# A change to a kernel

A Trainium2 kernel in raw Bass. Each change is traced through the code before it is run; then its result is given, and at the end why.

## The inputs

The reference program's inputs, by name, type and shape:

~~~text
x: float32 [8, 256, 256]
cond_64: float32 [8, 64]
fside_16xSxS_0: float32 [16, 256, 256]
mask_BxS_bk0: bool [8, 256]
L0_cond_wt: float32 [8, 256]
L0_cond_wg: float32 [8, 64]
L0_cond_w_gate: float32 [8, 256, 128]
L0_cond_w_up: float32 [8, 256, 128]
L0_cond_w_down: float32 [8, 128, 256]
L0_cond_sw_gate: float32 [256, 256]
L0_cond_sw_up: float32 [256, 256]
L0_cond_sw_down: float32 [256, 256]
L0_ffn_Wg: float32 [256, 8]
L0_ffn_bg: float32 [8]
L0_ffn_W1: float32 [8, 256, 512]
L0_ffn_b1: float32 [8, 512]
L0_ffn_W2: float32 [8, 512, 256]
L0_ffn_b2: float32 [8, 256]
L1_cond_g_in: float32 [256]
L1_cond_null_attn_bias: float32 [16]
L1_cond_Wq: float32 [256, 1024]
L1_cond_Wkv: float32 [256, 128]
L1_cond_Wo: float32 [1024, 256]
L1_cond_g_out: float32 [256]
L1_ffn_gate_w: float32 [16, 256]
L1_ffn_expert_bias: float32 [16]
L1_ffn_w1: float32 [16, 128, 256]
L1_ffn_b1: float32 [16, 128]
L1_ffn_w2: float32 [16, 256, 128]
L1_ffn_b2: float32 [16, 256]
L1_ffn_w3: float32 [16, 128, 256]
L1_ffn_b3: float32 [16, 128]
L1_ffn_sw1: float32 [256, 256]
L1_ffn_sb1: float32 [256]
L1_ffn_sw2: float32 [256, 256]
L1_ffn_sb2: float32 [256]
L1_ffn_sw3: float32 [256, 256]
L1_ffn_sb3: float32 [256]
~~~

## The kernel

This version passes the check below. Parts that the changes do not touch are left out, as marked.

~~~python
from contextlib import ExitStack
import concourse.bass as bass
from concourse import mybir
F32 = mybir.dt.float32
F16 = mybir.dt.float16
I32 = mybir.dt.int32
U32 = mybir.dt.uint32
U8 = mybir.dt.uint8
ALU = mybir.AluOpType
ACT = mybir.ActivationFunctionType
AX_X = mybir.AxisListType.X
P = 128
BATCH, SEQ, DIM = 8, 256, 256
TOKENS = BATCH * SEQ
TT = TOKENS // P
KD = DIM // P
PAIRS = 2 * TOKENS
RING = 4
ROWS = 8
PAIR = 2
DEEP = 3
ROWS_DEEP = 2 * PAIR * DEEP
HEADS, DH = 16, 64
QT = SEQ // P
KEYS0, KEYS1 = 1 + P, 1 + SEQ
KEYS = KEYS0 + KEYS1
# ... lines 27 to 29 left out
NPAIR = HEADS // 2
QUAD = 4
CHUNKS = 2
UNITS = CHUNKS * TT // QUAD
KEPT = 4
ZROW = DIM + 8
# ... lines 36 to 39 left out
def live(s0, off, n):
    return not isinstance(s0, int) or 0 <= s0 + off < n
def wait(eng, sem, value):
    if not isinstance(value, int) or value > 0:
        eng.wait_ge(sem, value)
def steps(eng, n, body, lead, lag, first=RING, by=RING):
# ... lines 46 to 57 left out
    def __init__(self, sem, name, depth=RING, part_of=None):
# ... lines 59 to 67 left out
        self.before = list(ring.count)
# ... lines 69 to 71 left out
        self.after = list(ring.count)
# ... lines 73 to 106 left out
class Shared:
    def __init__(self, sem, name, kept, per_quad, x_of, hT, parts, w_in, w_out, b_in):
# ... lines 109 to 112 left out
        self.h_leaky = sem(f"{name}_h_leaky") if b_in is None else None
# ... lines 114 to 118 left out
    def gated_after(self, i):
        return self.parts_after(i) if self.b_in is None else 2 * KEPT + i + 1
class Attention:
    def __init__(self, sem, loads):
# ... lines 123 to 132 left out
        self.kT_fixed = sem("c_kT_fixed")
# ... lines 134 to 139 left out
        self.v_ready = sem("c_v_ready")
        self.qr_mm = sem("c_qr_mm")
        self.qr_ready = sem("c_qr_ready")
        self.s_mm = sem("c_s_mm")
        self.mask_ready = sem("c_mask_ready")
        self.bm_ready = sem("c_bm_ready")
# ... lines 146 to 152 stand in the diff
        self.o_ready = sem("c_o_ready")
        self.wo_mm = sem("c_wo_mm")
        self.out_raw = sem("c_out_raw")
# ... lines 156 to 158 left out
def build(nc, io):
    ctx = ExitStack()
    with ctx:
        def sb(name, shape, dt=F32):
            return ctx.enter_context(nc.sbuf_tensor(name, shape, dt))
        def sem(name):
            return ctx.enter_context(nc.semaphore(name))
        def carve(region, sizes):
            at, parts = 0, []
            for n in sizes:
                parts.append(region[:, at:at + n])
                at += n
            return parts
        x2 = sb("x2", [P, TT, DIM])
        acc = sb("acc", [P, TT, DIM])
        region_ac = sb("region_ac", [P, 10784])
        region_bd = sb("region_bd", [P, 22534])
        work = sb("work", [P, 8752])
        a_gu, a_down, a_sgu, a_sdown = carve(region_ac, [4096, 2048, 1024, 512])
# ... lines 178 to 182 left out
        a_wr = region_bd[:, 0:DEEP * PAIR * 2 * KD * P].rearrange("p (r n) -> p r n", r=DEEP * PAIR)
        a_hT = region_bd[:, 20480:20480 + 2 * CHUNKS * QUAD * P]
        a_parts = region_bd[:, 14400:14400 + KEPT * 2 * QUAD * P]
        c_wq, c_wkk, c_wvv, c_wo, c_bias = carve(region_ac, [2048, 256, 256, 2048, HEADS * KEYS])
        c_wq = c_wq.rearrange("p (k n) -> p k n", k=KD)
        c_wkk = c_wkk.rearrange("p (k n) -> p k n", k=KD)
        c_wvv = c_wvv.rearrange("p (k n) -> p k n", k=KD)
        c_wo = c_wo.rearrange("p (j n) -> p j n", j=NPAIR)
        c_bias = c_bias.rearrange("p (h n) -> p h n", h=HEADS)
        b_w1, b_w2, b_b1, b_b2 = carve(region_bd, [RING * 1024, 8192, 32, 2048])
        b_w1 = b_w1.rearrange("p (r n) -> p r n", r=RING)
# ... lines 194 to 201 stand in the diff
        d_s2 = d_s2.rearrange("p (k n) -> p k n", k=2)
        d_b13 = d_b13.rearrange("p (j e) -> p j e", j=2)
        d_stage, d_tmp = carve(d_wr, [2 * 2 * QT * ZROW, 960])
# ... lines 205 to 207 left out
        t_raw, t_key, t_tmp, t_oh, t_top, t_den, t_pos, t_dest, t_cmp, t_cnt, t_val, t_row = carve(
# ... lines 209 to 212 left out
        d_wr = d_wr.rearrange("p (r n) -> p r n", r=DEEP * PAIR)
        d_b2 = d_b2.rearrange("p (e n) -> p e n", e=16)
        d_free, d_hT, d_parts = carve(region_ac, [KD * TOKENS, 2 * CHUNKS * QUAD * P, KEPT * 2 * QUAD * P])
        rows, inner, ys, gat = carve(work, [ROWS_DEEP * DIM, 2560, RING * DIM, 2048])
# ... lines 217 to 220 left out
        b_xT, b_hT = carve(inner, [512, 2048])
        xT, hT = carve(inner, [DEEP * PAIR * DIM, RING * PAIR * P])
        logitsT = hT.rearrange("p (r n) -> p r n", r=2)
        xT = xT.rearrange("p (r i k n) -> p r i k n", r=DEEP, i=PAIR, k=KD)
        hT = hT.rearrange("p (r i n) -> p r i n", r=RING, i=PAIR)
# ... lines 226 to 229 left out
        rt_lg, rt_key, rt_tmp, rt_oh1, rt_oh2, rt_sc, rt_pos, rt_small = carve(gat, [256] * 8)
        eq_tile = ys[:, 0:768].bitcast(F16)
        eq_row = work[:, 0:TT * P].bitcast(F16).rearrange("p (k n) -> p k n", k=2 * TT)
        ys = ys.rearrange("p (r n) -> p r n", r=RING)
# ... lines 234 to 245 stand in the diff
        c_p = c_p.rearrange("p (r n) -> p r n", r=2)
        c_pT = c_pT.rearrange("p (r n) -> p r n", r=2)
        c_oT = c_oT.rearrange("p (r n) -> p r n", r=2)
        c_min = c_small[:, 0:4].rearrange("p (o i) -> p o i", o=2)
        c_sum = c_small[:, 4:12].rearrange("p (r o i) -> p r o i", r=2, o=2)
        c_rec = c_small[:, 12:16].rearrange("p (o i) -> p o i", o=2)
# ... lines 252 to 266 left out
        ident = sb("ident", [P, P])
# ... lines 268 to 287 left out
        d_sb2 = sb("d_sb2", [P, DIM])
        g_out = sb("g_out", [P, DIM])
        nvb = sb("nvb", [P, DH])
# ... lines 291 to 293 left out
        mask8 = sb("mask8", [P, BATCH, SEQ], U8)
# ... lines 295 to 301 left out
        psX = ctx.enter_context(nc.psum_tensor("psX", [P, 512], F32))
        psH = ctx.enter_context(nc.psum_tensor("psH", [P, 2, 512], F32))
        psHT = ctx.enter_context(nc.psum_tensor("psHT", [P, 2, 512], F32))
        psY = ctx.enter_context(nc.psum_tensor("psY", [P, 512], F32))
        psL = ctx.enter_context(nc.psum_tensor("psL", [P, 512], F32))
        psM = ctx.enter_context(nc.psum_tensor("psM", [P, 512], F32))
        router_x = [b[:, 0:DIM].rearrange("p (k n) -> p k n", k=KD) for b in (psX, psY)]
        pair_x = [b.rearrange("p (i k n) -> p i k n", i=PAIR, k=KD) for b in (psX[:, :], psL[:, :], psHT[:, 0, :])]
        pair_h = [b.rearrange("p (i j n) -> p i j n", i=PAIR, j=2) for b in (psH[:, 0, :], psH[:, 1, :], psHT[:, 1, :])]
        pair_y = [b.rearrange("p (i n) -> p i n", i=PAIR) for b in (psY[:, :], psM[:, :])]
        ffn_x = [b[:, 0:DIM].rearrange("p (k n) -> p k n", k=KD) for b in (psX, psL)]
        ffn_h = [psH[:, 0, :], psH[:, 1, :], psHT[:, 0, :], psHT[:, 1, :]]
        quad_x = [b[:, 0:DIM].rearrange("p (k n) -> p k n", k=KD) for b in (psX, psY, psHT[:, 0, :], psHT[:, 1, :])]
        shared_y = [b[:, 0:DIM] for b in (psX, psY)]
        last_y = [b[:, 0:DIM] for b in (psX, psY, psL, psM)]
        ffn_y = [b[:, 0:DIM] for b in (psY, psM)]
        rows_x = psX[:, :].rearrange("p (k i n) -> p k i n", k=KD, i=QT)
        keys_x = psX[:, 0:SEQ]
        values_x = psX[:, SEQ:512].rearrange("p (i n) -> p i n", i=QT)
        y0_dram = nc.dram_tensor("y0_scratch", [TOKENS, DIM], F32, kind="Internal").ap()
# ... lines 322 to 346 left out
        def slot_rows(f, off):
            ring = d_rows if f.name == "df" else rows
            return ring[:, off % len(f.loaded.sems), 0:DIM]
        def rows_landed(f, s0, off):
            return f.loaded.sems[off % len(f.loaded.sems)], done_dmas(f.loaded, s0, off)
        def stage(name, experts, src, loads, eps):
            s = Stage(sem, name, experts, src, 16 * loads, eps)
            s.pair_dram = nc.dram_tensor(f"{name}_pairs", [PAIRS + s.NT * P, DIM], F32, kind="Internal").ap() if name != "a" else None
            s.slot_dram = nc.dram_tensor(f"{name}_slots", [s.NT * P, DIM], F32, kind="Internal").ap() if name == "a" else None
            s.slots_stored = {"a": lambda: Use(slots_stored, (s.NT + 1) // PAIR), "b": lambda: Use(results_moved, s.NT), "d": lambda: None}[name]()
# ... lines 357 to 361 left out
        def ffn(name, n, hw, hk, kind, st, w_in, w_out, b_in, b_out):
            f = Ffn(sem, name, n, hw, hk, kind, st, w_in, w_out, b_in, b_out)
            f.loaded = Use(rows_gathered_deep if kind == "leaky" else rows_gathered, n) if kind != "silu" else None
            f.outs = n if kind == "gelu" else (n + 1) // PAIR
# ... lines 366 to 370 left out
        fA = ffn("af", A.NT, 256, 1, "leaky", st=A,
                 w_in=lambda j, k, t: a_wr[:, t % (DEEP * PAIR), k * 2 * P + j * P:k * 2 * P + (j + 1) * P],
                 w_out=lambda j, e: one(a_down, e), b_in=None, b_out=None)
        fB = ffn("bf", B.NT, 512, 4, "gelu", st=B,
                 w_in=lambda j, k, r: b_w1[:, r, (k * 4 + j) * P:(k * 4 + j + 1) * P],
                 w_out=lambda j, e: b_w2[:, bass.ds(e, 1), j, :].rearrange("p o n -> p (o n)"),
                 b_in=lambda e: one(b_b1, e).unsqueeze(2).to_broadcast([P, 4, P]), b_out=lambda e: one(b_b2, e))
# ... lines 378 to 418 left out
        def pe_router_quads(pe, st, w):
            def turn_back(q):
                pe.wait_ge(logitsT_ready, q + 1)
                for t in range(QUAD * q, QUAD * q + QUAD):
                    at = (t % QUAD) * P
# ... lines 424 to 462 left out
        def pe_shared_in(pe, sh, i):
# ... lines 464 to 469 left out
            for n, bank in enumerate((psH, psHT)):
                at = (n * CHUNKS + c) * P
# ... lines 472 to 536 left out
        def act_shared_keep(act, sh, i):
            c = i % CHUNKS
            act.wait_ge(sh.h_mm, i + 1)
            for n, bank in enumerate((psH, psHT)):
                part = sh.parts[:, i, n, :]
                if sh.b_in is None:
                    nc.scalar.copy(part, bank[:, c, :]).then_inc(sh.part_ready, 1)
# ... lines 544 to 546 left out
        def act_shared_silu(act, sh, i):
            if i == 0:
                act.wait_ge(sh.part_ready, 2 * KEPT)
            part = sh.parts[:, i, 0, :]
            nc.scalar.activation(part, part, ACT.Silu).then_inc(sh.part_ready, 1)
# ... lines 552 to 556 left out
        def act_shared_y(act, sh, q):
            for t in range(QUAD * q, QUAD * q + QUAD):
                act.wait_ge(sh.y_mm, t + 1)
                nc.scalar.copy(acc[:, t, :], shared_y[t % 2]).then_inc(sh.y_out, 1)
# ... lines 561 to 563 left out
        def act_shared_rest_a(act, sh):
            def turned(first, last):
                for t in range(first, last):
                    act.wait_ge(B.tok_turned, t + 1)
                    wait(act, B.logits_done, t - 1)
                    nc.scalar.copy(xrT[:, t % 2, :, :], router_x[t % 2]).then_inc(B.tokT_ready, 1)
# ... lines 570 to 585 left out
        def dve_shared_new(dve, sh, i):
# ... lines 587 to 589 left out
            if sh.b_in is None:
                dve.wait_ge(sh.h_ready, i - KEPT + 1)
                dve.wait_ge(sh.h_mm, i + 1)
                at = KEPT + 2 * (i - KEPT)
                nc.vector.tensor_scalar(own, gate, 0.01, None, ALU.mult).then_inc(sh.h_leaky, 1)
                dve.wait_ge(sh.h_leaky, at + 1)
                nc.vector.tensor_tensor(own, own, gate, ALU.max).then_inc(sh.h_leaky, 1)
                dve.wait_ge(sh.h_leaky, at + 2)
# ... lines 598 to 602 left out
        def pe_ffn_pairs(pe, f):
            experts = Experts(pe, f)
            def turn(p):
                wait(pe, f.xT_ready, p - DEEP + 1)
# ... lines 607 to 611 left out
            def products_in(p):
                pe.wait_ge(f.xT_ready, p + 1)
                wait(pe, f.h_ready, p - DEEP + 1)
# ... lines 615 to 677 left out
        def load_broadcast(eng, dst, name, s):
            ap = dst.rearrange("p a n -> p (a n)") if dst.ndim == 3 else dst
            eng.dma_start(ap, io[name].to_broadcast([P, io[name].shape[1]])).then_inc(s, 16)
        def act_router_quads(act, st):
            def logits(q):
# ... lines 683 to 685 left out
                nc.scalar.copy(logitsT[0:st.E, q % 2, :], psH[0:st.E, q % 2, :]).then_inc(logitsT_ready, 1)
            for t in range(TT):
                act.wait_ge(st.tok_turned, t + 1)
                nc.scalar.copy(a_xT[:, :, t * P:(t + 1) * P], quad_x[t % QUAD]).then_inc(st.tokT_ready, 1)
# ... lines 690 to 692 left out
        def act_ffn_pairs(act, f):
# ... lines 694 to 697 left out
            def place_w(p):
                wait(act, f.h_mm, p - DEEP + 1)
                for t in f.tiles(p):
                    nc.scalar.copy(f.w_ring[:, t % (DEEP * PAIR), :], f.w_of(experts.of(t))).then_inc(f.w_ready, 1)
            def copy_x(p):
                n = len(f.tiles(p))
                act.wait_ge(f.turned, p + 1)
                wait(act, f.h_mm, p - DEEP + 1)
                nc.scalar.copy(xT[:, p % DEEP, 0:n, :, :], pair_x[p % DEEP][:, 0:n, :, :]).then_inc(f.xT_ready, 1)
            def gate(p):
# ... lines 708 to 710 left out
                if f.kind == "leaky":
                    nc.scalar.mul(hT[:, p % RING, 0:n, :], pair_h[p % DEEP][:, 0:n, 0, :], 0.01).then_inc(f.h_pre, 1)
# ... lines 713 to 735 left out
        def act_ffn_b(act, f):
            experts = Experts(act, f)
            def copy_x(s0, o):
# ... lines 739 to 741 left out
                nc.scalar.copy(b_xT[:, h, :, :], ffn_x[h]).then_inc(f.xT_ready, 1)
# ... lines 743 to 782 left out
        def dve_ffn_pairs(dve, f):
# ... lines 784 to 822 left out
            def homes(p):
                for t in f.tiles(p):
                    dve.wait_ge(*rows_landed(f, 0, t))
                n, t, at = len(f.tiles(p)), PAIR * p, PAIR * p % ROWS
# ... lines 827 to 842 left out
        def dve_route(dve, st):
# ... lines 844 to 861 left out
            half = rt_small[:, 128:160]
# ... lines 863 to 885 left out
            v.tensor_tensor(sc, lg, per_token(w1), ALU.subtract).then_inc(st.exp_wanted, 1)
# ... lines 887 to 915 left out
            done(v.tensor_tensor(eq, eq, token_id1[:, :, :].rearrange("p c t -> p (c t)").unsqueeze(2).to_broadcast([P, 2 * TT, NT]),
                                 ALU.mult))
            for k in range(0, 2 * TT, QUAD):
                v.tensor_tensor(eq_row[:, k:k + QUAD, :], row_f[:, k:k + QUAD].unsqueeze(2).to_broadcast([P, QUAD, P]),
                                iota_p16[:, :].unsqueeze(1).to_broadcast([P, QUAD, P]), ALU.is_equal).then_inc(st.eqrow_ready, 1)
            dve.wait_ge(st.inv_done, 1)
            done(v.tensor_copy(inv_c[:, :, 0:NT], psL[:, 0:128].rearrange("p (c a) -> p c a", c=2)[:, :, 0:NT]))
# ... lines 923 to 927 left out
            done(v.tensor_tensor(cmp, end_e[0:1, 0:E - 1].unsqueeze(1).to_broadcast([1, NT, E - 1]),
                                 iota_t[0:1, 0:NT].unsqueeze(2).to_broadcast([1, NT, E - 1]), ALU.is_le))
# ... lines 930 to 932 left out
            if st is B:
                past = inv_c[:, 0, 0:NT]
                done(v.tensor_scalar(inv_c[:, 1, 0:NT], inv_c[:, 1, 0:NT], 0.0, float(TOKENS), ALU.is_gt, ALU.mult))
# ... lines 936 to 941 left out
            done(v.reciprocal(den, den))
# ... lines 943 to 948 left out
            done(v.reciprocal(den, den))
# ... lines 950 to 952 left out
        def act_route(act, st):
            n = TT * st.E
            act.wait_ge(st.exp_wanted, 1)
            nc.scalar.activation(rt_sc[:, 0:n], rt_sc[:, 0:n], ACT.Exp, scale=0.5 if st is A else 0.2).then_inc(st.exp_done, 1)
        def pool_gather_rows(pool, st, first, last):
            f = st.ffn
            if first == 0:
                pool.wait_ge(st.routed, 1)
                if st is B:
                    wait_dmas(pool, st.token_stored)
            for t in range(first, last):
                if st is B and t >= ROWS:
                    pool.wait_ge(f.turned, t - ROWS + 1)
                elif st is A and t >= ROWS_DEEP:
                    pool.wait_ge(f.turned, (t - ROWS_DEEP) // PAIR + 1)
# ... lines 968 to 976 left out
        def pool_scatter_results(pool, st):
            f = st.ffn
            for t in range(st.NT):
                if t % PAIR == 0:
                    pool.wait_ge(f.y_out, t // PAIR + 1)
                    pool.wait_ge(st.homed, 2 * (t // PAIR) + 2)
                pool.indirect_dma_start(out=st.pair_dram, out_offset=bass.IndirectOffsetOnAxis(ap=home[:, t:t + 1], axis=0),
                                        in_=d_ys[:, t % ROWS, :], in_offset=None).then_inc(st.slots_stored.sems[t % ROWS], 16)
        def sp_load_rows(sp, st):
# ... lines 986 to 988 left out
            at = [sp.alloc_register(f"{f.name}_start{r}") for r in range(RING)]
            for t in range(f.n):
                if t >= ROWS:
                    p = (t - ROWS) // PAIR
                    sp.wait_ge(f.turned, p + 1)
                    sp.wait_ge(st.homed, 2 * p + 2)
                sp.reg_load(at[t % RING], tile_start[0:1, t:t + 1])
                row = sp.snap(at[t % RING], min_val=0, max_val=16 * TOKENS - P)
# ... lines 997 to 1015 left out
        def pool_slots(pool, st, between=None):
            behind = ROWS + 3
            for t in range(ROWS, st.NT + behind):
# ... lines 1019 to 1022 left out
                if between is not None:
# ... lines 1024 to 1037 left out
        def sp_store_slots(sp, st):
            f, tiles = st.ffn, by_tile(st.slot_dram).rearrange("t p d -> p t d")
            for p in range(f.outs):
                n, at = len(f.tiles(p)), PAIR * (p % 2)
                sp.wait_ge(f.y_out, p + 1)
                sp.dma_start(tiles[:, PAIR * p:PAIR * p + n, :], ys[:, at:at + n, :]).then_inc(st.slots_stored.sems[p % RING], 16)
        def sp_store_tokens(sp, st, store):
            def body(s0, u):
                sp.wait_ge(st.combined, s0 + u + 1)
                store(s0, u)
            steps(sp, TT, body, 0, 0)
        C = Attention(sem, 16 * 6)
        def pe_null(pe):
            pe.wait_ge(C.kT_fixed, 2)
            for j in range(NPAIR):
# ... lines 1053 to 1070 stand in the diff
            if j == 0:
                pe.wait_ge(C.kT_ready, b + 1)
            wait(pe, C.score_ready, 2 * p)
            for i, (a, z) in enumerate(((0, KEYS0), (KEYS0, KEYS))):
                for o in range(2):
                    half = slice(DH * o, DH * o + DH)
                    last = pe.matmul(psH[:, o, a:z], c_qr[half, j % 2, i * P:(i + 1) * P], c_kT[half, 0:z - a],
                                     start=True, stop=True)
# ... lines 1079 to 1085 stand in the diff
                last.then_inc(C.p_turned, 1)
        def pe_sum(pe, p, j, b):
            for s in C.pT_ready:
# ... lines 1089 to 1099 stand in the diff
            pe.wait_ge(C.o_ready, p + 1)
            if j == 0:
                wait(pe, C.out_raw, 2 * b)
            for i in range(QT):
                last = pe.matmul(psM[:, i * DIM:(i + 1) * DIM], c_oT[:, j % 2, i * P:(i + 1) * P], c_wo[:, j, :],
                                 start=(j == 0 and i == 0), stop=(j == NPAIR - 1), skip_group_check=True)
            last.then_inc(C.wo_mm, 1)
        def pe_rows(pe, b):
            pe.wait_ge(C.xn_ready, 2 * b + 2)
            wait(pe, C.v_ready, b)
            if b >= 3:
                pe.wait_ge(D.psx_read, 2 * (b - 3) + 1)
            for i in range(QT):
                for k in range(KD):
                    last = pe.transpose(rows_x[:, k, i, :], c_xn[:, i, k * P:(k + 1) * P], ident[:, :])
            last.then_inc(C.xn_turned, 1)
        def pe_kv(pe, b, odd):
            pe.wait_ge(C.xnT_ready, 2 * b + 2)
            for k in range(KD):
                pe.matmul(keys_x, c_wkk[:, k, :], c_xnT[:, odd, k, :],
                          start=(k == 0), stop=(k == KD - 1))
            for i in range(QT):
                for k in range(KD):
                    last = pe.matmul(values_x[:, i, :], c_xnT[:, odd, k, i * P:(i + 1) * P], c_wvv[:, k, :],
                                     start=(k == 0), stop=(k == KD - 1))
            last.then_inc(C.kv_mm, 1)
        def pe_z_turn(pe, b):
# ... lines 1127 to 1130 left out
            else:
                pe.wait_ge(C.v_ready, 3)
            pe.wait_ge(D.token_ready, 4 * b + 2)
            for i in range(QT):
                for k in range(KD):
                    last = pe.transpose(rows_x[:, k, i, :], d_stage[:, b % 2, 0, i, k * P:(k + 1) * P], ident[:, :])
# ... lines 1137 to 1144 left out
        def pe_z_counts(pe, b, bank):
            pe.wait_ge(D.onehot_ready, b + 1)
            if b < BATCH - 3:
                pe.wait_ge(C.v_ready, b + 4)
# ... lines 1149 to 1154 left out
            own, earlier = oh16[:, 32 * b:32 * b + 32], prev16[:, :].unsqueeze(1).to_broadcast([P, QT, 16])
# ... lines 1156 to 1164 left out
        def pe_z_tables(pe):
            pe.wait_ge(D.dest_ready, BATCH + 1)
            for j in range(4):
                last = pe.matmul(psL[:, 48 * j:48 * j + 48], t_den[:, j:j + 1].to_broadcast([P, P]), ident[:, 0:48],
                                 start=True, stop=True)
            last.then_inc(D.prefix_done, 1)
        def pe_dispatch_end(pe):
# ... lines 1172 to 1177 left out
            pe_z_logits(pe, BATCH - 1, psL)
# ... lines 1179 to 1183 left out
        def pe_batch(pe, b, odd, first, last):
            for j in range(NPAIR):
                p = 8 * b + j
                before = not (first and j == 0)
                if before:
                    pe_sum(pe, p - 1, (j - 1) % NPAIR, b - (j == 0))
                if not (last and j == NPAIR - 1):
                    pe_scores(pe, p + 1, (j + 1) % NPAIR, b + (j + 1) // NPAIR)
# ... lines 1192 to 1201 left out
                    pe_z_turn(pe, b - 1)
                if j == 4 and not last:
                    pe_rows(pe, b + 1)
# ... lines 1205 to 1211 stand in the diff
            for b in range(BATCH):
                batch(eng, b, b % 2, b == 0, b == BATCH - 1)
        def pe_attention(pe):
# ... lines 1215 to 1217 left out
            pe_queries(pe, 0, 0, 0, 0)
            pe_queries(pe, 1, 1, 0, 0)
            pe_scores(pe, 0, 0, 0)
            batches(pe, pe_batch)
            pe_sum(pe, NPAIR * BATCH - 1, NPAIR - 1, BATCH - 1)
            pe_out(pe, NPAIR * BATCH - 1, NPAIR - 1, BATCH - 1)
        def act_rowsT(act, b, odd):
            act.wait_ge(C.xn_turned, b + 1)
            wait(act, C.kv_mm, b - 1)
            for k in range(KD):
                nc.scalar.activation(c_xnT[:, odd, k, :], rows_x[:, k, :, :].rearrange("p i n -> p (i n)"), ACT.Identity,
                                     scale=g_in[:, k:k + 1]).then_inc(C.xnT_ready, 1)
        def act_mask(act, b):
            wait(act, C.bm_ready, 16 * b)
# ... lines 1232 to 1243 stand in the diff
            for i, (a, z) in enumerate(((0, KEYS0), (KEYS0, KEYS))):
                nc.scalar.activation(c_p[:, o, a:z], c_sc[:, o, a:z], ACT.Exp, scale=-1.0,
                                     bias=c_min[:, o, i:i + 1], accum_out=c_sum[:, j % 2, o, i:i + 1]
                                     ).then_inc(C.p_ready, 1)
        def act_pT(act, p):
            act.wait_ge(C.p_turned, 2 * p + 1)
            wait(act, C.pv_mm, p)
            nc.scalar.copy(c_pT[:, 0, :], psHT[:, 0, 0:3 * P]).then_inc(C.pT_ready[0], 1)
        def act_zT(act, b):
            act.wait_ge(D.tok_turned, b + 1)
            nc.scalar.copy(acc[:, QT * b:QT * b + QT, :].rearrange("p i n -> p (i n)"), psX[:, :]).then_inc(D.tokT_ready, 1)
# ... lines 1255 to 1262 left out
            nc.scalar.activation(in_mv[:, :, 0], in_mv[:, :, 0], ACT.Silu).then_inc(D.exp_done, 1)
            act_shared_keep(act, sh, 3)
        def act_batch(act, b, odd, first, last):
# ... lines 1266 to 1279 stand in the diff
                    act_zT(act, b - 2)
                if j == 7 and last:
                    act_zT(act, b - 1)
# ... lines 1283 to 1293 stand in the diff
                row = one(x2[:, :, :], 2 * b + i)
                nc.vector.scalar_tensor_tensor(out=row, in0=c_gat[:, i, 0, :], scalar=gates[:, 0, bass.ds(2 * b + i, 1)], in1=row,
                                               op0=ALU.mult, op1=ALU.add).then_inc(B.combine_step, 1)
# ... lines 1297 to 1312 left out
        def dve_rows(dve, b):
            dve.wait_ge(C.rstd_done, b + 1)
            wait(dve, C.xn_turned, b)
            for i in range(QT):
                nc.vector.tensor_scalar(c_xn[:, i, :], one(x2[:, :, :], 2 * b + i), in_mv[:, i, 0:1], in_rstd[:, i:i + 1],
                                        ALU.subtract, ALU.mult).then_inc(C.xn_ready, 1)
        def dve_k(dve, b):
            dve.wait_ge(C.kv_mm, b + 1)
            wait(dve, C.s_mm, 8 * b)
            nc.vector.tensor_copy(c_kT[:, 1:KEYS1], keys_x).then_inc(C.kT_ready, 1)
        def dve_v(dve, b):
            dve.wait_ge(C.kv_mm, b + 1)
            wait(dve, C.pv_mm, 8 * b)
            nc.vector.scalar_tensor_tensor(out=c_v, in0=values_x[:, :, 0:DH], scalar=-float(DH) ** 0.5,
                                           in1=nvb[:, :].unsqueeze(1).to_broadcast([P, QT, DH]), op0=ALU.mult, op1=ALU.add
                                           ).then_inc(C.v_ready, 1)
        def dve_scores_wait(dve, p):
            dve.wait_ge(C.s_mm, p + 1)
            dve.wait_ge(C.bm_ready, 2 * p + 2)
            wait(dve, C.p_ready, 4 * p)
        def dve_scores(dve, p, j, o):
            for i, (a, z) in enumerate(((0, KEYS0), (KEYS0, KEYS))):
# ... lines 1335 to 1357 stand in the diff
                nc.vector.tensor_tensor(one(acc[:, :, :], 2 * b + i), psM[:, i * DIM:(i + 1) * DIM], c_nullo, ALU.add).then_inc(C.out_raw, 1)
        def dve_out_stats(dve, b):
# ... lines 1360 to 1368 left out
        def dve_out(dve, b):
            dve.wait_ge(C.out_rstd, b + 1)
            for i in range(QT):
                row = one(acc[:, :, :], 2 * b + i)
                nc.vector.tensor_scalar(row, row, out_mv[:, i, 0:1], out_rstd[:, i:i + 1], ALU.subtract, ALU.mult).then_inc(C.z_step, 1)
# ... lines 1374 to 1379 left out
        def dve_key(dve, b, bank):
# ... lines 1381 to 1384 left out
            nc.vector.tensor_tensor(t_key, logits, d_eb[:, :].unsqueeze(1).to_broadcast([P, QT, 16]), ALU.add).then_inc(D.psx_read, 1)
        t_work = t_tmp.rearrange("p (c i e) -> p c i e", c=2, i=QT)
        def per_row(ap):
            return ap.unsqueeze(2).to_broadcast([P, QT, 16])
        def dve_best(dve, b, c):
            top, tmp, rank = t_top[:, 2 * c:2 * c + 2], t_work[:, 0, :, :], rank8[:, 0:16].unsqueeze(1).to_broadcast([P, QT, 16])
# ... lines 1391 to 1410 left out
        def both_of(ap):
            return ap.rearrange("p i e -> p (i e)").unsqueeze(1).to_broadcast([P, 2, QT * 16])
# ... lines 1413 to 1422 left out
        def dve_place(dve, b, bank):
            dve.wait_ge(D.prefix_done, b + 1)
            nc.vector.tensor_tensor(t_pos, bank[:, 0:32].rearrange("p (i e) -> p i e", i=QT),
                                    region_of[:, :].unsqueeze(1).to_broadcast([P, QT, 16]), ALU.add).then_inc(D.psx_read, 1)
# ... lines 1427 to 1441 left out
        def dve_tables(dve):
# ... lines 1443 to 1450 left out
            settling(v.tensor_tensor(cmp, c_e.unsqueeze(2).to_broadcast([P, 16, TT]),
                                     iota_128[:, :].unsqueeze(1).to_broadcast([P, 16, TT]), ALU.is_gt))
            settling(v.tensor_scalar(val[:, 1, :], c_e, -float(P), 0.0, ALU.add, ALU.max))
# ... lines 1454 to 1460 left out
            settling(v.tensor_tensor(st, end, nt, ALU.subtract))
            dve_settled(dve)
            settling(v.tensor_scalar(before, st, tile_col[:, 0:1], None, ALU.is_le))
            settling(v.scalar_tensor_tensor(out=val[:, 2, :], in0=st, scalar=-float(P), in1=region_of[:, :], op0=ALU.mult, op1=ALU.add))
# ... lines 1465 to 1467 left out
            settling(v.tensor_tensor(val, val, before.unsqueeze(1).to_broadcast([P, 4, 16]), ALU.mult))
# ... lines 1469 to 1475 left out
            v.tensor_copy(tile_tab[0:1, :, 0:48], psL[0:1, 0:96].rearrange("p (j a) -> p j a", j=2)).then_inc(D.routed, 1)
            own, first, keep, dump = home_f[:, :], t_row[:, 0:48], inv_c[:, 0, :], inv_c[:, 1, :]
            settling(v.tensor_scalar(own, psL[:, 48:96], tile_col[:, 0:1], None, ALU.add))
            dve_settled(dve)
            settling(v.tensor_tensor(first, own, psL[:, 96:144], ALU.is_ge))
            settling(v.tensor_tensor(keep, own, psL[:, 144:192], ALU.is_lt))
# ... lines 1482 to 1487 left out
        def dve_gates_d(dve):
# ... lines 1489 to 1494 left out
            settling(v.reciprocal(den, den))
            dve_settled(dve)
            settling(v.tensor_tensor(gates[:, :, :], d_sel[:, :, :], den.unsqueeze(1).to_broadcast([P, 2, TT]), ALU.mult))
# ... lines 1498 to 1523 left out
                dve_counted(dve, b - 2)
        def dve_batch(dve, b, odd, first, last):
# ... lines 1526 to 1544 stand in the diff
                    dve.wait_ge(C.out_step, 4 * b - 2)
                if j == 2 and not last:
                    dve.wait_ge(B.combined, 2 * b + 4)
                if j == 3 and not last:
                    dve.wait_ge(C.row_step, 4 * b + 6)
# ... lines 1550 to 1555 stand in the diff
                    dve_out_stats(dve, b - 1)
                if j == 2 and not first:
                    dve_out_moments(dve, b - 1)
# ... lines 1559 to 1566 left out
                if j == 5 and not first:
                    dve_out(dve, b - 1)
                dve_dispatch(dve, b, j, last)
        def dve_attention(dve):
            dve.wait_ge(fB.y_out, B.NT)
            nc.vector.tensor_copy(c_kT[:, 0:1], nk2[:, :]).then_inc(C.kT_fixed, 1)
            nc.vector.tensor_scalar(nvb[:, :], nvb[:, :], float(DH) ** 0.5, None, ALU.mult).then_inc(C.kT_fixed, 1)
            dve.wait_ge(C.kT_fixed, 2)
            dve.wait_ge(x_loaded, 16)
            dve_first(dve, 0)
            dve_second(dve, 0)
            dve.wait_ge(B.combined, 2)
            dve_row_stats(dve, 0)
            dve.wait_ge(C.row_step, 2)
# ... lines 1581 to 1584 left out
            nc.vector.tensor_copy(c_nullo, psM[:, 0:DIM]).then_inc(C.null_mm, 1)
            dve.wait_ge(C.null_mm, 2)
            dve_k(dve, 0)
            dve_v(dve, 0)
# ... lines 1589 to 1596 stand in the diff
            dve.wait_ge(C.out_step, 4 * BATCH - 2)
            dve_out_moments(dve, BATCH - 1)
# ... lines 1599 to 1609 left out
            dve_key(dve, BATCH - 1, psL)
# ... lines 1611 to 1619 left out
        def pool_bm(pool, b, p, j, o):
# ... lines 1621 to 1623 left out
            pool.tensor_tensor(c_bm[:, 2 * (j % 2) + o, :], c_mp, c_bias[:, 2 * j + o, :], ALU.subtract).then_inc(C.bm_ready, 1)
# ... lines 1625 to 1631 left out
        def pool_pairs(pool, b, h):
# ... lines 1633 to 1636 left out
            if h < 2 * QT:
                i, c = divmod(h, 2)
                result, gate = c_gat[:, i, c, :], gates[:, c, bass.ds(2 * b + i, 1)]
                pool.tensor_tensor(result, result, gate.to_broadcast([P, DIM]), ALU.mult).then_inc(C.weighted, 1)
# ... lines 1641 to 1650 left out
        def pool_z(pool, b):
# ... lines 1652 to 1654 left out
            for i in range(QT):
                pool.tensor_tensor(d_stage[:, b % 2, 0, i, 0:DIM], acc[:, 2 * b + i, :], g_out[:, :], ALU.mult).then_inc(D.token_ready, 1)
        def pool_z_again(pool, b):
# ... lines 1658 to 1661 left out
            pool.tensor_copy(d_stage[:, b % 2, 1, :, 0:DIM], d_stage[:, b % 2, 0, :, 0:DIM]).then_inc(D.token_ready, 1)
            pool.tensor_copy(d_stage[:, b % 2, :, :, DIM:DIM + 1].rearrange("p c i o -> p c (i o)"), id_d[:, :, 2 * b:2 * b + 2]
# ... lines 1664 to 1673 left out
        def pool_batch(pool, b, odd, first, last):
            for j in range(NPAIR):
                p = 8 * b + j
                over = (j + 2) // NPAIR
                for o in range(2):
# ... lines 1679 to 1685 left out
                    if not (last and over):
                        pool_bm(pool, b + over, p + 2, (j + 2) % NPAIR, o)
# ... lines 1688 to 1704 left out
        def pool_biases(pool, t):
# ... lines 1706 to 1708 left out
            if n in (0, 1):
                a = (0, KEYS0)[n]
                pool.tensor_copy(c_bias[:, :, a:a + 1].rearrange("p h o -> p (h o)"), nullb[:, :]).then_inc(C.bias_ready, 1)
            elif n in (2, 4):
                a = (1, KEYS0 + 1 + P)[(n - 2) // 2]
# ... lines 1714 to 1718 left out
        def pool_attention(pool):
            for a in (0, KEYS0):
# ... lines 1721 to 1738 left out
        def sp_load_d(sp):
# ... lines 1740 to 1745 left out
            sp.dma_start(first_rows, stage_zero.unsqueeze(1).to_broadcast([P, 16, ZROW])).then_inc(D.weights_loaded, 16)
# ... lines 1747 to 1758 left out
        first = [(a_wt, "a_wt"), (condT, "condT"), (a_wgT, "a_wgT")]
# ... lines 1760 to 1763 left out
        def _(sp):
# ... lines 1765 to 1782 left out
            sp.dma_start(c_bias[:, :, 1:KEYS0], bias[0, :, :, 0:P]).then_inc(C.loaded, 16)
            sp.wait_ge(fB.turned, 4 * RING)
            sp.dma_start(c_bias[:, :, KEYS0 + 1:KEYS], bias[1]).then_inc(C.loaded, 16)
# ... lines 1786 to 1814 left out
        def _(pool):
            pool.memset(ident[:, :], 0.0).then_inc(consts_made, 1)
# ... lines 1817 to 2021 left out
~~~

## The check

Each version is built for the chip and then run in the instruction-level simulator with its race detector on. The run must end, and the outputs must be finite and agree with the reference within bounds. A version can fail by a data race, a semaphore race, a deadlock, NaN or inf, wrong values, a read of memory that it has not written, or a refusal by the build. The simulator fills memory that was never written with NaN and refuses most reads of bytes that still belong to an earlier tile.

## Change 1, to the kernel above

~~~diff
--- before.py
+++ after.py
@@ -146,7 +146,7 @@
         self.score_ready = sem("c_score_ready")
         self.p_ready = sem("c_p_ready")
         self.rec_done = sem("c_rec_done")
-        self.rec_ready = sem("c_rec_ready")
+        self.p_normal = sem("c_p_normal")
         self.p_turned = sem("c_p_turned")
         self.pT_ready = [sem("c_pT_even"), sem("c_pT_odd")]
         self.pv_mm = sem("c_pv_mm")
@@ -194,8 +194,8 @@
         b_w2 = b_w2.rearrange("p (e k n) -> p e k n", e=8, k=4)
         b_b1 = b_b1.rearrange("p (e n) -> p e n", e=8)
         b_b2 = b_b2.rearrange("p (e n) -> p e n", e=8)
-        d_w13, d_w2, d_s13, d_s2, d_b13, d_b2, d_sb13, c_kT, c_over, d_wr = carve(
-            region_bd, [8192, 4096, 1024, 512, 32, 4096, 4, KEYS1, 2 * P, DEEP * PAIR * 2 * KD * P])
+        d_w13, d_w2, d_s13, d_s2, d_b13, d_b2, d_sb13, c_kT, d_wr = carve(
+            region_bd, [8192, 4096, 1024, 512, 32, 4096, 4, KEYS1, DEEP * PAIR * 2 * KD * P])
         d_w13 = d_w13.rearrange("p (e k n) -> p e k n", e=16, k=KD)
         d_w2 = d_w2.rearrange("p (e n) -> p e n", e=16)
         d_s13 = d_s13.rearrange("p (k n) -> p k n", k=KD)
@@ -234,12 +234,11 @@
         d_ys = gat.rearrange("p (r n) -> p r n", r=ROWS)
         gat = gat.rearrange("p (r c n) -> p r c n", r=RING, c=2)
         (c_xn, c_xnT, c_qr, c_v, c_bm, c_sc, c_p, c_pT, c_nullo, c_oT, c_mp, c_small, c_gat) = carve(
-            work, [512, 1024, 1024, 128, 4 * KEYS, 2 * KEYS, 2 * KEYS, 768, DIM, 512, KEYS, 24, 1024])
+            work, [512, 1024, 512, 128, 4 * KEYS, 2 * KEYS, 2 * KEYS, 768, DIM, 512, KEYS, 24, 1024])
         c_gat = c_gat.rearrange("p (r c n) -> p r c n", r=QT, c=2)
         c_xn = c_xn.rearrange("p (i n) -> p i n", i=QT)
         c_xnT = c_xnT.rearrange("p (o k n) -> p o k n", o=2, k=KD)
         c_qr = c_qr.rearrange("p (r n) -> p r n", r=2)
-        c_over = c_over.rearrange("p (i o n) -> p i o n", i=QT, o=2)
         c_v = c_v.rearrange("p (j n) -> p j n", j=QT)
         c_bm = c_bm.rearrange("p (r n) -> p r n", r=4)
         c_sc = c_sc.rearrange("p (r n) -> p r n", r=2)
@@ -1053,18 +1052,12 @@
                 last = pe.matmul(psM[:, 0:DIM], nv2[:, 0:1].to_broadcast([P, P]), c_wo[:, j, :], start=(j == 0), stop=(j == NPAIR - 1))
             last.then_inc(C.null_mm, 1)
         def pe_queries(pe, k, j, odd, b):
-            if j == 0 and b is not None:
+            if j == 0:
                 pe.wait_ge(C.xnT_ready, 2 * b + 2)
-            wait(pe, C.qr_ready, k)
-            if b is not None:
-                for c in range(KD):
-                    last = pe.matmul(psY[:, 0:SEQ], c_wq[:, c, j * P:(j + 1) * P], c_xnT[:, odd, c, :],
-                                     start=(c == 0), stop=(c == KD - 1))
-            if live(k, -2, 1 << 30):
-                wait(pe, C.rec_ready, k - 1)
-                for i in range(QT):
-                    last = pe.transpose(psY[:, SEQ + i * P:SEQ + (i + 1) * P], c_over[:, i, :, :].rearrange("p o n -> p (o n)"),
-                                        ident[:, :])
+            wait(pe, C.qr_ready, k - 1)
+            for c in range(KD):
+                last = pe.matmul(psY[:, SEQ * (j % 2):SEQ * (j % 2) + SEQ], c_wq[:, c, j * P:(j + 1) * P], c_xnT[:, odd, c, :],
+                                 start=(c == 0), stop=(c == KD - 1))
             last.then_inc(C.qr_mm, 1)
         def pe_scores(pe, p, j, b):
             pe.wait_ge(C.qr_ready, p + 1)
@@ -1079,7 +1072,7 @@
             last.then_inc(C.s_mm, 1)
         def pe_turn(pe, p):
             for o in range(2):
-                pe.wait_ge(C.p_ready, 4 * p + 2 * o + 2)
+                pe.wait_ge(C.p_normal, 2 * p + o + 1)
                 wait(pe, C.pT_ready[o], p)
                 for n, at in enumerate((1, KEYS0 + 1, KEYS0 + 1 + P)):
                     last = pe.transpose(psHT[:, o, n * P:(n + 1) * P], c_p[:, o, at:at + P], ident[:, :])
@@ -1089,11 +1082,12 @@
                 pe.wait_ge(s, p + 1)
             if j == 0:
                 pe.wait_ge(C.v_ready, b + 1)
-            wait(pe, C.o_ready, p)
+            wait(pe, C.o_ready, p - 1)
+            half = SEQ * (j % 2)
             for n, keys, queries in ((0, 0, slice(0, SEQ)), (1, 1, slice(P, SEQ))):
                 at = slice(n * SEQ, n * SEQ + queries.stop - queries.start)
                 for o in range(2):
-                    last = pe.matmul(psL[DH * o:DH * o + DH, queries], c_v[:, keys, :], c_pT[:, o, at],
+                    last = pe.matmul(psL[DH * o:DH * o + DH, half + queries.start:half + queries.stop], c_v[:, keys, :], c_pT[:, o, at],
                                      start=(n == 0), stop=(n == 1))
             last.then_inc(C.pv_mm, 1)
         def pe_out(pe, p, j, b):
@@ -1205,7 +1199,8 @@
                 if j == 5 and not last:
                     pe_kv(pe, b + 1, 1 - odd)
                 over = (j + 2) // NPAIR
-                pe_queries(pe, p + 2, (j + 2) % NPAIR, (odd + over) % 2, None if last and over else b + over)
+                if not (last and over):
+                    pe_queries(pe, p + 2, (j + 2) % NPAIR, (odd + over) % 2, b + over)
                 if before:
                     pe_out(pe, p - 1, (j - 1) % NPAIR, b - (j == 0))
         def batches(eng, batch):
@@ -1232,12 +1227,14 @@
             m = mask8[:, bass.ds(b, 1), :].rearrange("p o n -> p (o n)")
             for dst, src in ((c_mp[:, 1:KEYS0], m[:, 0:P]), (c_mp[:, KEYS0 + 1:KEYS], m)):
                 nc.scalar.activation(dst, src, ACT.Copy, scale=-HIDDEN_KEY, bias=HIDDEN_KEY).then_inc(C.mask_ready, 1)
-        def act_queries(act, k, j, new):
+        def act_queries(act, k, j):
             act.wait_ge(C.qr_mm, k + 1)
             wait(act, C.s_mm, k - 1)
-            wait(act, C.o_ready, k - 3)
-            a, z = 0 if new else SEQ, 2 * SEQ if live(k, -2, 1 << 30) else SEQ
-            nc.scalar.mul(c_qr[:, j % 2, a:z], psY[:, a:z], -(float(DH) ** -0.5)).then_inc(C.qr_ready, 1)
+            nc.scalar.mul(c_qr[:, j % 2, :], psY[:, SEQ * (j % 2):SEQ * (j % 2) + SEQ], -(float(DH) ** -0.5)).then_inc(C.qr_ready, 1)
+        def act_o(act, p, j):
+            act.wait_ge(C.pv_mm, p + 1)
+            wait(act, C.wo_mm, p - 1)
+            nc.scalar.copy(c_oT[:, j % 2, :], psL[:, SEQ * (j % 2):SEQ * (j % 2) + SEQ]).then_inc(C.o_ready, 1)
         def act_exp(act, p, j, o):
             act.wait_ge(C.score_ready, 2 * p + o + 1)
             wait(act, C.p_turned, 2 * p + o - 1)
@@ -1266,14 +1263,16 @@
             for j in range(NPAIR):
                 p = 8 * b + j
                 more = not (last and j == NPAIR - 1)
+                if not (first and j == 0):
+                    act_o(act, p - 1, j + 1)
                 act_pT(act, p)
                 if more:
                     act_exp(act, p + 1, j + 1, 0)
+                    act_exp(act, p + 1, j + 1, 1)
+                if not (last and j + 2 >= NPAIR):
+                    act_queries(act, p + 2, j)
                 if j == 4 and not last:
                     act_rowsT(act, b + 1, 1 - odd)
-                act_queries(act, p + 2, j, not (last and j + 2 >= NPAIR))
-                if more:
-                    act_exp(act, p + 1, j + 1, 1)
                 if j == 5 and not last:
                     act_mask(act, b + 1)
                 if j == 2 and b >= 2:
@@ -1283,11 +1282,12 @@
         def act_attention(act):
             act_rowsT(act, 0, 0)
             act_mask(act, 0)
-            act_queries(act, 0, 0, True)
-            act_queries(act, 1, 1, True)
+            act_queries(act, 0, 0)
+            act_queries(act, 1, 1)
             act_exp(act, 0, 0, 0)
             act_exp(act, 0, 0, 1)
             batches(act, act_batch)
+            act_o(act, NPAIR * BATCH - 1, NPAIR - 1)
         def dve_first(dve, b):
             dve.wait_ge(C.pairs_loaded, 32 * b + 32)
             for i in range(QT):
@@ -1335,23 +1335,18 @@
                 last = nc.vector.tensor_tensor_reduce(c_sc[:, o, a:z], psH[:, o, a:z], c_bm[:, 2 * (j % 2) + o, a:z], 1.0, -LOWEST,
                                                       ALU.add, ALU.min, c_min[:, o, i:i + 1])
             last.then_inc(C.score_ready, 1)
-        def dve_sums(dve, p, j):
-            dve.wait_ge(C.p_ready, 4 * p + 4)
-            nc.vector.reciprocal(c_rec, c_sum[:, j % 2, :, :]).then_inc(C.rec_done, 1)
-        def dve_over(dve, p):
-            dve.wait_ge(C.rec_done, p + 1)
-            wait(dve, C.qr_mm, p + 2)
-            nc.vector.tensor_copy(c_over, c_rec.rearrange("p o i -> p i o").unsqueeze(3).to_broadcast([P, QT, 2, DH])
-                                  ).then_inc(C.rec_ready, 1)
+        def dve_normal(dve, p, j, o):
+            dve.wait_ge(C.p_ready, 4 * p + 2 * o + 2)
+            nc.vector.reciprocal(c_rec[:, o, :], c_sum[:, j % 2, o, :]).then_inc(C.rec_done, 1)
+            dve.wait_ge(C.rec_done, 2 * p + o + 1)
+            for i, (a, z) in enumerate(((0, KEYS0), (KEYS0, KEYS))):
+                part = c_p[:, o, a + 1:z]
+                last = nc.vector.tensor_scalar(part, part, c_rec[:, o, i:i + 1], None, ALU.mult)
+            last.then_inc(C.p_normal, 1)
         def dve_pT(dve, p):
             dve.wait_ge(C.p_turned, 2 * p + 2)
             wait(dve, C.pv_mm, p)
             nc.vector.tensor_copy(c_pT[:, 1, :], psHT[:, 1, 0:3 * P]).then_inc(C.pT_ready[1], 1)
-        def dve_o(dve, p, j):
-            dve.wait_ge(C.pv_mm, p + 1)
-            dve.wait_ge(C.qr_ready, p + 3)
-            wait(dve, C.wo_mm, p - 1)
-            nc.vector.tensor_tensor(c_oT[:, j % 2, :], psL[:, 0:SEQ], c_qr[:, j % 2, SEQ:2 * SEQ], ALU.mult).then_inc(C.o_ready, 1)
         def dve_out_raw(dve, b):
             dve.wait_ge(C.wo_mm, 8 * b + 8)
             for i in range(QT):
@@ -1526,19 +1521,10 @@
             for j in range(NPAIR):
                 p = 8 * b + j
                 more = not (last and j == NPAIR - 1)
-                if not (first and j == 0):
-                    dve_o(dve, p - 1, j + 1)
                 dve_dispatch_start(dve, b, j, last)
-                if j == 0 and not first:
-                    dve_v(dve, b)
                 if more:
                     dve_scores_wait(dve, p + 1)
-                dve_sums(dve, p, j)
-                if more:
                     dve_scores(dve, p + 1, j + 1, 0)
-                if j == 6 and not last:
-                    dve_k(dve, b + 1)
-                dve_over(dve, p)
                 if j == 1 and not first:
                     dve.wait_ge(C.out_raw, 2 * b)
                 if j == 2 and not first:
@@ -1550,6 +1536,13 @@
                 dve_pT(dve, p)
                 if more:
                     dve_scores(dve, p + 1, j + 1, 1)
+                if j == 0 and not first:
+                    dve_v(dve, b)
+                if j == 6 and not last:
+                    dve_k(dve, b + 1)
+                if more:
+                    dve_normal(dve, p + 1, j + 1, 0)
+                    dve_normal(dve, p + 1, j + 1, 1)
                 if j == 0 and not first:
                     dve_out_raw(dve, b - 1)
                 if j == 1 and not first:
@@ -1589,8 +1582,9 @@
             dve_scores_wait(dve, 0)
             for o in range(2):
                 dve_scores(dve, 0, 0, o)
+            for o in range(2):
+                dve_normal(dve, 0, 0, o)
             batches(dve, dve_batch)
-            dve_o(dve, NPAIR * BATCH - 1, NPAIR - 1)
             dve_out_raw(dve, BATCH - 1)
             dve.wait_ge(C.out_raw, 2 * BATCH)
             dve_out_stats(dve, BATCH - 1)
~~~

### Trace

1. Hunks, in order.
 - Semaphore `rec_ready` becomes `p_normal`.
 - `region_bd` loses `c_over` (256 columns), so `d_wr` moves down.
 - `work`: `c_qr` shrinks from 1024 to 512 columns, and every later part moves down 512.
 - `pe_queries`: halves of `psY` by `j % 2`, wait `qr_ready >= k - 1`, transposes of `c_over` gone.
 - `pe_turn` waits on `p_normal`.
 - `pe_sum`: halves of `psL`, wait `o_ready >= p - 1`.
 - `pe_batch`: no queries past the end.
 - ACT: `act_queries` copies one half; new `act_o` (`psL` to `c_oT`); new order.
 - DVE: `dve_sums`, `dve_over` and `dve_o` go; `dve_normal` scales `c_p` in place; `dve_v` and `dve_k` move later.

2. Space. KEYS = 129 + 257 = 386. The new `work` sum is 512+1024+512+128+1544+772+772+768+256+512+386+24+1024 = 8234 of 8752. `region_bd`: 8192+4096+1024+512+32+4096+4+257 = 18213, plus 3072 = 21285 of 22534. Both fit.

3. Do the moved parts meet older data? `c_nullo` now spans work columns 6032 to 6288, inside `ys` (5632 to 6656); formerly it spanned 6544 to 6800. Its DVE write follows `dve.wait_ge(fB.y_out, B.NT)`, `dve_first(dve, 0)` with its `pairs_loaded` wait, and `dve.wait_ge(B.combined, 2)`. The pair gathers read stage B's moved results, so the ring should be drained by then. `c_mp`, at 6800 to 7186, stays inside `gat`. `d_wr` starts at 18213 and shares columns up to 18496 with `a_parts` (14400 to 18496). The old start of 18469 also shared some. The printed `d_stage` writes come from `pool_z`, which uses `acc` after attention output, and from `pool_z_again`; any earlier padding write is left out. No fault is shown here.

4. New operands. `reciprocal(c_rec[:, o, :], c_sum[:, j % 2, o, :])` is [P,2] to [P,2]. `tensor_scalar(part, part, c_rec[:, o, i:i + 1], None, ALU.mult)` has one SBUF stream and a [P,1] scalar, which VectorE takes. `act_o` reads PSUM and writes SBUF fp32. All are legal.

5. Is `c_rec` read stale? The Trainium skill's VectorE page warns that a same-engine read-after-write of a [P,1] operand needs a semaphore. `dve.wait_ge(C.rec_done, 2 * p + o + 1)` is that wait: p=0 gives 1 and 2, p=1 gives 3 and 4, p=63 gives 127 and 128. The two scalings write disjoint columns, 1:129 and 130:386. Only the second increments `p_normal`; the DRAIN described there holds the start of the second after the first, and on VectorE's strict FIFO queue it finishes last.

6. Is `c_p` safe? `dve_normal(p, o)` waits `p_ready >= 4p+2o+2`, both exps of that o. `pe_turn` waits `2p+o+1` on `p_normal`. `act_exp(p+1, o)` waits `p_turned >= 2p+o+1`, so rewriting follows both scaling and transpose. The unscaled null columns 0 and 129 are never transposed, since reads start at 1, 130 and 258. `c_sum` slot reuse follows the same chain.

7. Is `c_oT` safe? `act_o(p)` waits `wo_mm >= p-1`: for p=2 that is 1, so `pe_out(0)` has finished with slot 0. Call `act_o(p-1, j+1)` has the parity of j-1, matching `pe_out`. The last call, p=63, waits `pv_mm >= 64`, which the trailing `pe_sum` supplies.

8. Does the new order deadlock? In a middle trip p, PE does `pe_sum(p-1)` on `pT_ready = p`, given in the previous trip, then `pe_scores(p+1)` on `qr_ready >= p+2`, given by ACT in trip p-1, and `score_ready >= 2p+2`, given by DVE in trip p-1. The transpose needs `p_normal = 2p+2`, also from trip p-1. DVE then passes `dve_scores_wait(p+1)`, `dve_pT(p)` and the second scores. ACT's exps give `p_ready = 4p+8`, and `dve_normal(p+1)` proceeds. The exact place of `pe_turn` is left out, but none of its needs points forward.

9. Batch boundaries. `dve_k` at j=6 needs `s_mm >= 8b+8`, produced by the scores already awaited in that trip. `kT_ready` is wanted at PE j=7. `dve_v` at j=0 needs `pv_mm >= 8b`, from the first `pe_sum` of that trip; `pe_sum(8b)` wants it at j=1. ACT's `rowsT` at j=4 now follows `act_queries(p+2)`; PE wants `xnT_ready` first at j=5. Last batch: `pe_queries` and `act_queries` both stop at k=63. No cycle appears.

10. Does sharing `psL` collide? It is [P, 512] fp32, 2048 bytes: one bank. `pe_sum(p)`'s wait on `o_ready` is only for `p-1`, which alone would let PE write one half while ACT reads the other. In trip p, though, `pe_sum(p-1)` follows `pe_out(p-2)`, which waited `o_ready >= p-1`, so `act_o(p-2)` is finished. For the trailing `pe_sum(63)`, `pe_out(62)` waited 63. That order is supplied by another instruction's wait.

11. Does the same hold for `psY`, also one bank? In the loop, `pe_queries(p+2)` follows `pe_scores(p+1)`, which waits `qr_ready >= p+2`, so every earlier copy is done. The prologue is different. It issues `pe_queries(pe, 0, 0, 0, 0)` and `pe_queries(pe, 1, 1, 0, 0)` adjacently, before any `pe_scores`. For k=1 the wait is `wait(pe, C.qr_ready, 0)`, and the helper emits nothing for 0. With j=1 there is no `xnT_ready` wait either.

12. Follow that to the machine. After query 0's two matmuls, `qr_mm` is 1. ACT's `act_queries(act, 0, 0)` waits `qr_mm >= 1` and reads `psY[:, 0:256]` on all partitions. PE at the same time may run query 1's two matmuls into `psY[:, 256:512]`. The columns differ but the bank and quadrants are the same. The Trainium skill's PSUM page says disjoint columns of one bank still collide between engines, and that reads come back wrong. Before the change `wait(pe, C.qr_ready, k)` held k=1 until ACT had copied. ACT's `act_mask(act, 0)` might delay the copy past the matmuls, but that is timing, not order.

13. Query 1's `start=True` clears bits of the whole bank, but query 0's group is closed, so its values remain. Byte overlap is absent, so only a bank-level check sees this. Elsewhere the kernel gives each 256-wide output in `quad_x` and `last_y` a bank of its own, as such a rule asks.

14. Weighing. Values, spaces, waits in the loop and the ends close. The one unordered pair is ACT's read of `psY` for query 0 against PE's write for query 1, a PSUM bank conflict met once, at the start of attention. Whether it is caught rests on the detector judging by bank and not by byte. The forecast is a data race, with a substantial chance of passing.

Verdict before the run: it fails with a data race (chance of passing: 42 in 100).

### Result

The version failed with a data race.

~~~text
PsumBankConflict: PSUM bank conflict (core 0): Activation READ(psY) and the earlier PE WRITE(psY) both use PSUM bank 5, partitions 0-31, and nothing orders them: the earlier instruction is PE instruction #1094 and engine Activation is only synchronized with PE instructions through #1092.
Prior Instruction I-7761 :  PE Matmult out=[dt.float32@psY_set+256:[[512, 128], [1, 256]]] in=[dt.float32@work_set+768:[[8752, 128], [1, 256]], dt.float32@region_ac_set+1152:[[10784, 128], [1, 128]]] start_tensor_calc=False stop_tensor_calc=True tile_size=(128, 128) tile_position=(0, 0)  update:S[c_qr_mm]++1
Current Instruction I-1642 : ACT Activation wait:S[c_qr_mm]>=1 out=[dt.float32@work_set+1536:[[8752, 128], [1, 256]]] in=[dt.float32@psY_set:[[512, 128], [1, 256]], 0, -0.125, 0] func=ActivationFunctionType.Identity  update:S[c_qr_ready]++1
~~~

## Trying a fix

Steps 11 and 12 found it. PE #1094 is query 1's last matmul (psY_set+256; weights region_ac_set+1152, so k=1, j=1); Activation I-1642 copies query 0 and is ordered only through #1092. `wait(pe, C.qr_ready, k - 1)` is the faulty line; k=1 needs a count of 1.

~~~diff
--- before.py
+++ after.py
@@ -1055,5 +1055,5 @@
             if j == 0:
                 pe.wait_ge(C.xnT_ready, 2 * b + 2)
-            wait(pe, C.qr_ready, k - 1)
+            wait(pe, C.qr_ready, k)
             for c in range(KD):
                 last = pe.matmul(psY[:, SEQ * (j % 2):SEQ * (j % 2) + SEQ], c_wq[:, c, j * P:(j + 1) * P], c_xnT[:, odd, c, :],
~~~

Query 1 now waits `qr_ready >= 1`, which ACT gives after reading query 0, needing nothing from query 1. In the loop `pe_scores(p + 1)` already waited for p + 2, so no new cycle arises. In `psL`, `pe_out` supplies the matching order. The remaining risk is a hidden fault: `c_nullo` moved into `ys`, or the later `dve_v` and `dve_k` against left-out dispatch waits. Passing is more likely than not. Chance of passing: 76 in 100.

The patched version gave wrong values.

~~~text
output 0 (8, 256, 256): relative error 8.295e-02 (under 2e-2 is asked for); farthest at (2, 209, 53): -0.4462577998638153 for -1.4953372478485107
~~~

### A second try, on top of the first

The bank conflict is gone, and a value fault that it hid now shows. `dve_v` builds `c_v` as -8 times the values plus `nvb`, which `dve_attention` scaled by 8: -8(v - nv). Before the change, `c_over` held the reciprocals and `act_queries` copied them through `-(float(DH) ** -0.5)`, so `dve_o` multiplied by -1/8 of each reciprocal and got v - nv, weighted. Now `dve_normal` applies the plain reciprocal and `act_o` copies plainly: `c_oT` is -8 times too large before `c_nullo` is added, and output 0 misses its bound with 8.295e-02. The repair can supply the -1/8 once per product. In `act_o` one line does it, needs no extra pass, and leaves `nvb`, whose other uses may be left out, alone.

~~~diff
--- before.py
+++ after.py
@@ -1235,5 +1235,5 @@
             act.wait_ge(C.pv_mm, p + 1)
             wait(act, C.wo_mm, p - 1)
-            nc.scalar.copy(c_oT[:, j % 2, :], psL[:, SEQ * (j % 2):SEQ * (j % 2) + SEQ]).then_inc(C.o_ready, 1)
+            nc.scalar.mul(c_oT[:, j % 2, :], psL[:, SEQ * (j % 2):SEQ * (j % 2) + SEQ], -(float(DH) ** -0.5)).then_inc(C.o_ready, 1)
         def act_exp(act, p, j, o):
             act.wait_ge(C.score_ready, 2 * p + o + 1)
~~~

The product of -8 in `c_v` and -1/8 in `act_o` is 1, both exact powers of two, so `c_oT` regains the old value apart from rounding. Operands, waits and counts stay the same, and ACT already runs this form in `act_queries`. The run reached its output comparison, so builds and orders held. Only a second value fault in a left-out line could remain. Chance of passing: 93 in 100.

The patched version passed the check.

The pass confirms both patches together: query 1 waits for ACT's read of query 0, and -1/8 restores the value factor. The middle run tested the wait alone. Nothing was run on a chip.

It cures both faults. It gives up the overlap of query 1's matmuls with that copy, which one bank forbids anyway. `psL` needs no mending: `pe_out` orders it. That `nvb` has other uses is a guess at left-out lines.

## Why change 1 failed

The first deciding rule is the Trainium skill's PSUM page, enforced by the detector's message: two engines may not touch one bank and quadrant together, disjoint columns included. Before change 1, the wait for `k` kept PE off `psY` until ACT had copied the earlier query.

The second rule is one of arithmetic: a constant folded into one operand has to be cancelled exactly once. Before change 1, `act_queries` scaled both halves of `psY`, the transposed reciprocals of `c_over` among them, and `dve_o` multiplied by the result. Deleting that path for `dve_normal` deleted the cancelling factor too, while `dve_v` stayed as it was. `c_nullo` is added unscaled in `dve_out_raw`, so the later normalisation of the row cannot take the wrong factor out.

A chip could be harmed whenever the two PSUM accesses overlap: the page reports wrong reads and `PSUM_COLLISION`, status 1004 (not run).

The trace in hindsight. Steps 11 and 12 decided the first run, with the right pair and cause. Step 14 is false at "Values, spaces, waits in the loop and the ends close": the values did not close. Step 4 checked the operands of `act_o` and `dve_normal` for legality and never followed the factor through them. The race report hid that fault, the next run showed it as wrong values, and the patched version passes. The first result settles step 14's doubt: the detector judges by bank. Step 3's drained ring and step 8's `pe_turn` place rested on left-out lines; step 5 leaned on a DRAIN claim the VectorE page qualifies.

To carry over. When the halves of a PSUM bank are used in turn, with one engine writing and another reading the same quadrants, find the wait that orders each write after the read of the other half. Check every trip, the first ones included, where the instruction that supplies that wait in the loop may not have run yet. When a scaling step is removed, check that its constant factor is not still compensated elsewhere.
